# A change to a kernel

A Trainium2 kernel in Tile. Each change is traced through the code before it is run; then its result is given, and at the end why.

## The kernel

This version passes the check below.

~~~python
from contextlib import ExitStack
import concourse.bass as bass
import concourse.tile as tile
from concourse import mybir
from concourse.masks import make_identity
from concourse._compat import with_exitstack
F32 = mybir.dt.float32
BF16 = mybir.dt.bfloat16
F16 = mybir.dt.float16
F32R = mybir.dt.float32r
AF = mybir.ActivationFunctionType
ALU = mybir.AluOpType
AX = mybir.AxisListType
LN_EPS = 1e-5
ATT_EPS = 1e-6
MIN_SCALE = 1e-12
BLK = 16
F16_EXPONENT = 0x7C00
SHORT = 1.0 - 2.0**-13
STEP = 2.0**12
DOWN = 1.0 - 3 * 2.0**-24
@with_exitstack
def kernel_body(
    ctx: ExitStack,
    tc: tile.TileContext,
    x: bass.AP,
    wq: bass.AP,
    bq: bass.AP,
    wk: bass.AP,
    bk: bass.AP,
    wv: bass.AP,
    bv: bass.AP,
    gamma: bass.AP,
    w_gate: bass.AP,
    w_up: bass.AP,
    w_down: bass.AP,
    out: bass.AP,
):
    nc = tc.nc
    B, C, L = x.shape
    FF = w_gate.shape[0]
    P = 128
    T = 2
    GT = T * P
    NG = C // GT
    N = B * NG
    KC = L // P
    NB = FF // 64
    HF = T * FF
    NIC = HF // P
    CB = P // BLK
    NS = NIC + T * L // P
    I32 = mybir.dt.int32
    U16 = mybir.dt.uint16
    ctx.enter_context(tc.manual_schedule())
    const = ctx.enter_context(tc.tile_pool(name="const", bufs=1))
    small = ctx.enter_context(tc.tile_pool(name="small", bufs=3))
    tok = ctx.enter_context(tc.tile_pool(name="tok", bufs=1))
    alg = ctx.enter_context(tc.tile_pool(name="alg", bufs=1))
    ps_tp = ctx.enter_context(tc.tile_pool(name="ps_tp", bufs=2, space=bass.MemoryType.PSUM))
    ps_gu = ctx.enter_context(tc.tile_pool(name="ps_gu", bufs=3, space=bass.MemoryType.PSUM))
    ps_od = ctx.enter_context(tc.tile_pool(name="ps_od", bufs=1, space=bass.MemoryType.PSUM))
    dram = ctx.enter_context(tc.tile_pool(name="dram", bufs=2, space=bass.MemoryType.DRAM))
    ps_at = ctx.enter_context(tc.tile_pool(name="ps_at", bufs=1, space=bass.MemoryType.PSUM))
    ps_gr = ctx.enter_context(tc.tile_pool(name="ps_gr", bufs=1, space=bass.MemoryType.PSUM))
    def group_of(t: bass.AP, n: int) -> bass.AP:
        b, g = divmod(n, NG)
        return t[b, g * GT : (g + 1) * GT, :].rearrange("(p t) d -> p t d", t=T)
    x_sb = {}
    def load_x(n: int):
        if n < N:
            xt = tok.tile([P, T, L], F32, tag="x", name=f"x_{n}", bufs=5)
            nc.sync.dma_start(xt, group_of(x, n))
            x_sb[n] = xt
    x_last = {}
    def reload_x(n: int, tag: str = "xl"):
        if 0 <= n < N:
            x_last[n] = tok.tile([P, T, L], F32, tag=tag, name=f"xl_{n}", bufs=2)
            nc.sync.dma_start(x_last[n], group_of(x, n))
    chunks = [(j0, min(4, NB - j0)) for j0 in range(0, NB, 4)]
    wgu_n = []
    load_x(0)
    for j0, nb in chunks:
        tag, bufs = ("h", 3) if len(wgu_n) < 2 else ("hqt", 1)
        w = tok.tile([P, HF], F32, tag=tag, name=f"wgu_n{j0}", bufs=bufs)
        rows = slice(j0 * 64, (j0 + nb) * 64)
        for p0, part, queue in ((0, w_gate, nc.sync if j0 else nc.scalar), (64, w_up, nc.sync)):
            queue.dma_start(
                w[p0 : p0 + 64, 0 : nb * L].rearrange("p (j k) -> p j k", k=L),
                part[rows, :].rearrange("(j p) k -> p j k", p=64),
            )
        wgu_n.append(w)
        load_x(len(wgu_n))
    wqk_n = const.tile([P, 2, KC, L], F32, tag="wqk_n", name="wqk_n")
    nc.sync.dma_start(wqk_n[:, 0], wq.rearrange("(t p) k -> p t k", p=P))
    nc.sync.dma_start(wqk_n[:, 1], wk.rearrange("(t p) k -> p t k", p=P))
    wv_sb = const.tile([P, KC, L + 2], F32, tag="wv", name="wv_sb")
    for i in range(2):
        o = i * (P + 1)
        nc.sync.dma_start(
            wv_sb[:, :, o : o + P], wv[:, i * P : (i + 1) * P].rearrange("(t p) k -> p t k", p=P)
        )
    bqk_col = const.tile([P, 2 * KC], F32, tag="bqk", name="bqk_col")
    nc.sync.dma_start(bqk_col[:, 0:KC], bq.rearrange("(c p) -> p c", p=P))
    nc.sync.dma_start(bqk_col[:, KC:], bk.rearrange("(c p) -> p c", p=P))
    nc.sync.dma_start(wv_sb[:, :, P], bv.rearrange("(c p) -> p c", p=P))
    gam = const.tile([P, 1], F32, tag="gam", name="gam")
    nc.sync.dma_start(gam, gamma.partition_broadcast(P))
    load_x(4)
    wd_n = tok.tile([P, NS * P], F32, tag="se", name="wd_n", bufs=1)[:, 0:HF]
    nc.sync.dma_start(
        wd_n.rearrange("p (t i) -> p t i", t=KC), w_down.rearrange("(t p) i -> p t i", p=P)
    )
    load_x(5)
    load_x(6)
    ident = const.tile([P, P], F32, tag="ident", name="ident")
    make_identity(nc, ident)
    nc.gpsimd.memset(wv_sb[:, :, L + 1 : L + 2], 1.0)
    xns = []
    for i in range(4):
        xn = const.tile([P, T, L + 1], F32, tag=f"xn{i}", name=f"xn{i}")
        nc.gpsimd.memset(xn[:, :, L : L + 1], 1.0)
        xns.append(xn)
    nc.scalar.activation(small.tile([P, 1], F32, tag="warm", name="warm"), ident[:, 0:1], AF.Silu)
    def largest(sc: bass.AP, src: bass.AP):
        nc.vector.tensor_reduce(
            sc, src.rearrange("p a (n k) -> p a n k", k=BLK), AX.X, ALU.max, apply_absolute_value=True
        )
    def inverse(sc: bass.AP, nm: str, turned=None) -> bass.AP:
        n = sc.shape[1]
        tag = "invw" if turned is None else "inv"
        inv = small.tile([P, NS * CB], F32, tag=tag, name=f"inv_{nm}", bufs=2)[:, 0:n]
        nc.vector.tensor_scalar(sc, sc, 1.0 / 6.0, MIN_SCALE, ALU.mult, ALU.max)
        if turned is None:
            nc.vector.reciprocal(inv, sc)
        else:
            nc.vector.reciprocal(inv.rearrange("p (g b) -> p g b", b=CB), turned)
        return inv
    def over(y: bass.AP, src: bass.AP, inv: bass.AP):
        a, n = src.shape[1], inv.shape[1]
        nc.vector.scalar_tensor_tensor(
            y.rearrange("p (a n k) -> p a n k", a=a, k=BLK),
            src.rearrange("p a (n k) -> p a n k", k=BLK),
            DOWN,
            inv.rearrange("p (a n) -> p a n", a=a).unsqueeze(3).to_broadcast([P, a, n // a, BLK]),
            ALU.mult,
            ALU.mult,
        )
    def scaled(src: bass.AP, y: bass.AP, nm: str, multiplier=nc.vector):
        a = src.shape[1]
        n = y.shape[1] // BLK
        sc = small.tile([P, NIC * CB], F32, tag="sch", name=f"sc_{nm}")[:, 0:n]
        largest(sc, src)
        inv = inverse(sc, nm)
        if multiplier is nc.vector:
            over(y, src, inv)
        else:
            nc.vector.tensor_scalar(inv, inv, DOWN, None, ALU.mult)
            multiplier.tensor_tensor(
                y.rearrange("p (a n k) -> p a n k", a=a, k=BLK),
                src.rearrange("p a (n k) -> p a n k", k=BLK),
                inv.rearrange("p (a n) -> p a n", a=a).unsqueeze(3).to_broadcast([P, a, n // a, BLK]),
                ALU.mult,
            )
        return sc, y, nm
    def short(y: bass.AP, nm: str):
        return short_part(grid_tile(y, nm), y, 0, y.shape[1])
    def grid_tile(y: bass.AP, nm: str):
        return tok.tile([P, NS * P], F16, tag="t", name=f"t_{nm}", bufs=2)[:, 0 : y.shape[1]]
    def short_part(t: bass.AP, y: bass.AP, lo: int, hi: int):
        upper = y.bitcast(BF16).rearrange("p (f two) -> p f two", two=2)[:, :, 1]
        nc.scalar.activation(t[:, lo:hi], upper[:, lo:hi], AF.Copy, scale=1.0 + 2.0**-9)
        return t
    def on_grid(t: bass.AP, nm: str):
        m = tok.tile([P, NS * P], BF16, tag="m", name=f"m_{nm}")[:, 0 : t.shape[1]]
        nc.vector.tensor_scalar(m.bitcast(U16), t.bitcast(U16), F16_EXPONENT, None, ALU.bitwise_and)
        nc.vector.tensor_scalar(m, m.bitcast(F16), 1.0, 96.0, ALU.max, ALU.mult)
        q = t.bitcast(BF16)
        nc.vector.tensor_tensor(q, m, t, ALU.add)
        nc.vector.tensor_tensor(q, q, m, ALU.subtract)
        return q
    def rounded(state, t) -> bass.AP:
        sc, y, nm = state
        q = on_grid(t, nm)
        nc.vector.tensor_tensor(
            y.rearrange("p (n k) -> p n k", k=BLK),
            q.rearrange("p (n k) -> p n k", k=BLK),
            sc.unsqueeze(2).to_broadcast([P, sc.shape[1], BLK]),
            ALU.mult,
        )
        return y
    def inv_sqrt_first(v: bass.AP, nm: str):
        shape = list(v.shape)
        y = small.tile(shape, F32, tag=f"isq_y{shape}", name=f"isq_y_{nm}")
        r = small.tile(shape, F32, tag=f"isq_r{shape}", name=f"isq_r_{nm}")
        nc.vector.tensor_scalar(y.bitcast(I32), v.bitcast(I32), 1, None, ALU.logical_shift_right)
        nc.vector.tensor_scalar(
            y.bitcast(I32), y.bitcast(I32), -1.0, float(0x5F3759DF), ALU.mult, ALU.add
        )
        return y, r
    def inv_sqrt_steps(dst: bass.AP, v: bass.AP, y: bass.AP, r: bass.AP):
        for i in range(3):
            nc.gpsimd.tensor_tensor(r, y, y, ALU.mult)
            nc.gpsimd.tensor_tensor(r, r, v, ALU.mult)
            nc.gpsimd.tensor_scalar(r, r, -0.5, 1.5, ALU.mult, ALU.add)
            nc.gpsimd.tensor_tensor(y if i < 2 else dst, y, r, ALU.mult)
    stats, xnt, xqt, hs, gates = {}, {}, {}, {}, {}
    grams, whole, ready = {}, {}, {}
    def statistics(*ns: int):
        ns = [n for n in ns if n < N]
        if not ns:
            return
        K = T * len(ns)
        mv = small.tile([P, 3 * T, 2], F32, tag="mv", name=f"mv_{ns[0]}")[:, 0:K, :]
        st = small.tile([P, 3 * T, 6], F32, tag="bn", name=f"bn_{ns[0]}", bufs=2)[:, 0:K, :]
        for i, n in enumerate(ns):
            for t in range(T):
                nc.vector.bn_stats(st[:, i * T + t, :], x_sb[n][:, t, :])
        for i in range(K):
            nc.vector.bn_aggr(mv[:, i, :], st[:, i, :])
        ve = small.tile([P, 3 * T], F32, tag="ve", name=f"ve_{ns[0]}", bufs=2)[:, 0:K]
        nc.vector.tensor_scalar(ve, mv[:, :, 1], LN_EPS, None, ALU.add)
        return ns, mv, ve, inv_sqrt_first(ve, f"ln{ns[0]}")
    def deviations(state):
        if state is None:
            return
        ns, mv, ve, first = state
        K = T * len(ns)
        rstd = small.tile([P, 3 * T], F32, tag="rstd", name=f"rstd_{ns[0]}")[:, 0:K]
        shift = small.tile([P, 3 * T], F32, tag="shift", name=f"shift_{ns[0]}")[:, 0:K]
        nc.gpsimd.tensor_scalar(shift, mv[:, :, 0], -1.0, None, ALU.mult)
        inv_sqrt_steps(rstd, ve, *first)
        nc.gpsimd.tensor_tensor(shift, shift, rstd, ALU.mult)
        for i, n in enumerate(ns):
            part = slice(i * T, (i + 1) * T)
            stats[n] = rstd[:, part], shift[:, part]
    def normalize(n: int):
        if n >= N:
            return
        rstd, shift = stats.pop(n)
        for t in range(T):
            nc.scalar.activation(
                xns[n % len(xns)][:, t, 0:L],
                x_sb[n][:, t, :],
                AF.Identity,
                scale=rstd[:, t : t + 1],
                bias=shift[:, t : t + 1],
            )
    def evict(dst: bass.AP, src: bass.AP):
        nc.scalar.copy(dst, src)
    def gram_step(n: int):
        if n >= N:
            return
        b, g = divmod(n, NG)
        if g == 0:
            grams[b] = ps_gr.tile([P, 512], F32, tag="gram", name=f"gram_{b}")
        xn = xns[n % len(xns)]
        for t in range(T):
            for c, o in ((0, 0), (1, L + 1)):
                nc.tensor.matmul(
                    grams[b][:, o : o + L + 1 - c * P],
                    xn[:, t, c * P : (c + 1) * P],
                    xn[:, t, c * P : L + 1],
                    start=(g == 0 and t == 0 and c == 0),
                    stop=(g == NG - 1 and t == T - 1),
                    skip_group_check=True,
                )
    def turn_xn(n: int):
        if n >= N:
            return
        xn = xns[n % len(xns)]
        tp = ps_tp.tile([P, 512], F32, tag="tp", name=f"tp_xn{n}")
        for c in range(KC):
            for t in range(T):
                o = c * GT + t * P
                nc.tensor.transpose(tp[:, o : o + P], xn[:, t, c * P : (c + 1) * P], ident)
        xt = tok.tile([P, KC, GT], F32, tag="xnt", name=f"xnt_{n}", bufs=10)
        evict(xt.rearrange("p c t -> p (c t)"), tp)
        xnt[n] = xt
    def tokens(n: int) -> bass.AP:
        return xns[n % len(xns)][:, :, 0:L]
    def scale_x(n: int):
        y = tok.tile([P, T * L], F32, tag="f", name=f"y_x{n}", bufs=2)
        return scaled(tokens(n), y, f"x{n}")
    HELD = 4
    def turn_xq(n: int, xq: bass.AP):
        tp = ps_tp.tile([P, 512], F32, tag="tp", name=f"tp_xq{n}")
        for o in range(0, T * L, P):
            nc.tensor.transpose(tp[:, o : o + P], xq[:, o : o + P], ident)
        xqt[n] = tok.tile([P, T, KC, P], F32, tag=f"xq{n % 3}", name=f"xqt_{n}", bufs=2)
        evict(xqt[n].rearrange("p t c k -> p (t c k)"), tp)
    scales, spread_sc, turned = {}, {}, {}
    def scale_h(n: int, m: int = N):
        ng = NS if m < N else NIC
        scales[n] = small.tile([P, NS * CB], F32, tag="scs", name=f"scs_{n}", bufs=2)[:, 0 : ng * CB]
        sc = scales[n].rearrange("p (b g) -> p g b", b=CB)
        src = hs.pop(n).rearrange("p (t f) -> p t f", t=T)
        largest(sc[:, 0:NIC, :], src)
        if m < N:
            largest(sc[:, NIC:, :], tokens(m))
        inv = inverse(scales[n], f"h{n}", sc)
        y = tok.tile([P, NS * P], F32, tag="y", name=f"y_h{n}", bufs=1)[:, 0 : ng * P]
        over(y[:, 0:HF], src, inv[:, 0 : NIC * CB])
        if m < N:
            over(y[:, HF:], tokens(m), inv[:, NIC * CB :])
        return y
    def turn_scales(key, tag: str = "se"):
        sc = scales.pop(key)
        n = sc.shape[1]
        tp = ps_tp.tile([P, 512], F32, tag="tp", name=f"tp_sc{key}")
        nc.tensor.transpose(tp[0:n, 0:P], sc, ident)
        st = small.tile([P, P], F32, tag="sct", name=f"sct_{key}", bufs=2)
        evict(st[0:n, :], tp[0:n, 0:P])
        there = dram.tile([NS * CB, P], F32, tag="there", name=f"there_{key}")
        nc.sync.dma_start(there[0:n, :], st[0:n, :])
        most = NS * P if tag == "se" else HF
        se = tok.tile([P, most], F32, tag=tag, name=f"se_{key}", bufs=1 if tag == "se" else 3)[:, 0 : n * BLK]
        nc.sync.dma_start(
            se,
            there[0:n, :]
            .rearrange("(b g) t -> b (g t)", b=CB)
            .unsqueeze(1)
            .to_broadcast([CB, BLK, n * BLK]),
        )
        spread_sc[key] = se
    def turn_q(n: int, q: bass.AP, tag: str = "qt"):
        F = q.shape[1]
        most = NS if tag == "qt" else NIC
        qt = tok.tile([P, most, P], BF16, tag=tag, name=f"qt_{n}", bufs=1 if tag == "qt" else 3)
        nc.sync.dma_start_transpose(qt[:, 0 : F // P, :], q)
        turned[n] = qt.rearrange("p g t -> p (g t)")
    def rescale_x(n: int, key: int):
        f = tok.tile([P, T * L], F32, tag="f", name=f"f_{n}", bufs=2)
        nc.gpsimd.tensor_tensor(f, turned[key][:, HF:], spread_sc[key][:, HF:], ALU.mult)
        return f
    def part(n: int, i: int):
        return tok.tile([P, T * L], F32R, tag=f"xq{i}", name=f"xq{i}_{n}", bufs=2)
    def part_a(n: int, f: bass.AP):
        a = part(n, 0)
        nc.scalar.activation(a, f, AF.Copy, scale=SHORT)
        xqt[n] = [a]
    def part_b(n: int, f: bass.AP):
        b = part(n, 1)
        nc.gpsimd.tensor_tensor(b, f, xqt[n][0].bitcast(F32), ALU.subtract)
        xqt[n].append(b)
    def part_m(n: int):
        a, b = xqt[n]
        m = part(n, 2)
        nc.vector.scalar_tensor_tensor(m, b.bitcast(F32), -STEP, a.bitcast(F32), ALU.mult, ALU.add)
        xqt[n] = [z.rearrange("p (t c k) -> p t c k", t=T, c=KC) for z in (a, b, m)]
    def rescale_h(n: int, lo: int = 0, hi: int = HF):
        if lo == 0:
            ht = tok.tile([P, HF], F32, tag="hqt", name=f"hqt_{n}", bufs=1)
            hqt[n] = ht.rearrange("p (g t) -> p g t", t=P)
        ht = hqt[n].rearrange("p g t -> p (g t)")
        nc.vector.tensor_tensor(ht[:, lo:hi], turned[n][:, lo:hi], spread_sc[n][:, lo:hi], ALU.mult)
        if hi == HF:
            turned.pop(n), spread_sc.pop(n)
    def gu_begin(n: int, t: int, i: int):
        j0, nb = chunks[i]
        if n not in hs:
            hs[n] = tok.tile([P, HF], F32, tag="h", name=f"h_{n}", bufs=3)
        gu = ps_gu.tile([P, 512], F32, tag="gu", name=f"gu_{n}_{t}_{i}")
        if n <= HELD:
            pairs = [(xqt[n][:, t, c, :], wp[i, c][:, 0 : nb * P]) for c in range(KC)]
        else:
            cols = slice(j0 * P, (j0 + nb) * P)
            pairs = [(xqt[n][k][:, t, c, :], wgu[k][:, c, cols]) for k in range(2) for c in range(KC)]
        for k, (x_k, w_k) in enumerate(pairs):
            nc.tensor.matmul(
                gu[:, : nb * P], x_k, w_k, start=(k == 0), stop=(k == len(pairs) - 1), skip_group_check=True
            )
        if n > HELD:
            nc.scalar.activation(gu[:, : nb * P], gu[:, : nb * P], AF.Copy, scale=1.0 + 1.0 / STEP)
        return n, t, i, gu
    def gu_end(state):
        n, t, i, gu = state
        j0, nb = chunks[i]
        if n > HELD:
            cols = slice(j0 * P, (j0 + nb) * P)
            for c in range(KC):
                nc.tensor.matmul(
                    gu[:, : nb * P],
                    xqt[n][2][:, t, c, :],
                    wgu[2][:, c, cols],
                    start=False,
                    stop=(c == KC - 1),
                    skip_group_check=True,
                )
        pair = gu[:, : nb * P].rearrange("p (j s f) -> p j s f", s=2, f=64)
        si = tok.tile([P, 4, 64], F32, tag="si", name=f"si_{n}_{t}_{i}", bufs=3)
        nc.scalar.activation(si[:, :nb, :], pair[:, :, 0, :], AF.Silu)
        up = tok.tile([P, 4, 64], F32, tag="up", name=f"up_{n}_{t}_{i}", bufs=3)
        nc.scalar.copy(up[:, :nb, :], pair[:, :, 1, :])
        o = t * FF + j0 * 64
        nc.gpsimd.tensor_tensor(
            hs[n][:, o : o + nb * 64],
            si[:, :nb, :].rearrange("p j f -> p (j f)"),
            up[:, :nb, :].rearrange("p j f -> p (j f)"),
            ALU.mult,
        )
    def gate_up(n: int, t: int, i: int):
        gu_end(gu_begin(n, t, i))
    hqt, ods = {}, {}
    def down(n: int, part: int, parts: int = 2, banks=None):
        half = NIC // T
        t, i = divmod(part, parts)
        if n not in ods:
            ods[n] = ps_od.tile([P, T, L], F32, tag="od", name=f"dn_{n}")
        size = (half + 1) // parts
        for i in range(i * size, (i + 1) * size):
            nc.tensor.matmul(
                ods[n][:, t, :],
                hqt[n][:, t * half + i, :],
                wdt[:, t * (half + 1) + i, :],
                start=(i == 0),
                stop=(i == half),
            )
    def gate_of(n: int):
        gates[n] = tok.tile([P, T, L], F32, tag="gate", name=f"gate_{n}", bufs=6)
        nc.scalar.activation(gates[n], ods.pop(n), AF.Silu)
        hqt.pop(n)
    zero = alg.tile([P, 512], BF16, tag="zero", name="zero")
    nc.gpsimd.memset(zero, 0.0)
    opened = {}
    def open_bank(pool, tag: str):
        od = pool.tile([P, 512], F32, tag=tag, name=f"zero_{tag}")
        nc.tensor.matmul(od, zero[:, 0:P], zero, start=True, stop=True)
        opened[tag] = od
    def keep_busy(count: int):
        for _ in range(count):
            nc.tensor.matmul(opened["at"], zero[:, 0:P], zero, start=True, stop=True)
    def preset(n: int, pool=ps_at, tag: str = "at"):
        m_b = whole[n // NG][1]
        ready[n] = pool.tile([P, T, L], F32, tag=tag, name=f"at_{n}")
        nc.scalar.copy(ready[n], m_b.unsqueeze(1).to_broadcast([P, T, L]))
    def attend(n: int):
        M = whole[n // NG][0]
        xt = xnt.pop(n)
        for t in range(T):
            for c in range(KC):
                nc.tensor.matmul(
                    ready[n][:, t, :],
                    xt[:, c, t * P : (t + 1) * P],
                    M[:, c, :],
                    start=False,
                    stop=(c == KC - 1),
                    skip_group_check=True,
                )
    def gated(n: int, od):
        nc.vector.tensor_tensor(gates[n], gates[n], od, ALU.mult)
    def finish(n: int, adder):
        if n < 0:
            return
        gate = gates.pop(n)
        adder.tensor_tensor(gate, gate, x_last.pop(n), ALU.add)
        to_store.append((n, gate))
    to_store = []
    def store():
        while to_store:
            n, gate = to_store.pop()
            nc.sync.dma_start(group_of(out, n), gate)
    def spread_rows(dst: bass.AP, t: bass.AP, nm: str):
        ps = ps_tp.tile([P, 512], F32, tag="tp", name=f"pb_{nm}")
        for c in range(KC):
            nc.tensor.transpose(
                ps[:, c * P : (c + 1) * P], t[:, c : c + 1].to_broadcast([P, P]), ident
            )
        evict(dst, ps[:, 0:L])
    def attention(b: int):
        gram = grams[b]
        S = alg.tile([P, KC, L + 1], F32, tag="S", name=f"S_{b}")
        evict(S[:, 0, :], gram[:, 0 : L + 1])
        evict(S[:, 1, P : L + 1], gram[:, L + 1 : L + 2 + P])
        yield
        ps = ps_tp.tile([P, 512], F32, tag="tp", name=f"pS_{b}")
        nc.tensor.transpose(ps[:, 0:P], S[:, 0, P:L], ident)
        evict(S[:, 1, 0:P], ps[:, 0:P])
        u_b = alg.tile([P, L], F32, tag="row", name=f"ub_{b}", bufs=2)
        spread_rows(u_b, S[:, :, L], f"u{b}")
        yield
        n2 = small.tile([P, 2 * KC], F32, tag="n2", name=f"n2_{b}", bufs=1)
        ru = small.tile([P, 2 * KC], F32, tag="ru", name=f"ru_{b}", bufs=1)
        Q = alg.tile([P, KC, L], F32, tag="Q", name=f"Q_{b}")
        yield
        xs = []
        for i, (pool, tag) in enumerate(
            ((ps_tp, "tp"), (ps_tp, "tp"), (ps_gu, "gu"), (ps_od, "od"))
        ):
            ps = pool.tile([P, 512], F32, tag=tag, name=f"px_{b}_{i}")
            for k in range(KC):
                nc.tensor.matmul(
                    ps[:, 0 : L + 1],
                    wqkt[:, k, i * P : (i + 1) * P],
                    S[:, k, :],
                    start=(k == 0),
                    stop=(k == KC - 1),
                )
            xs.append(ps)
        yield
        for i, ps in enumerate(xs):
            s, t = divmod(i, KC)
            prod = alg.tile([P, L], F32, tag="prod", name=f"prod_{b}_{i}")
            nc.vector.scalar_tensor_tensor(
                prod,
                ps[:, 0:L],
                1.0,
                wqk_n[:, s, t, :],
                ALU.mult,
                ALU.mult,
                accum_out=n2[:, i : i + 1],
            )
            nc.vector.tensor_copy(ru[:, i : i + 1], ps[:, L : L + 1])
            if s == 0:
                nc.vector.scalar_tensor_tensor(
                    Q[:, t, :], u_b, bqk_col[:, i : i + 1], ps[:, 0:L], ALU.mult, ALU.add
                )
        r = small.tile([P, 2 * KC], F32, tag="r", name=f"r_{b}", bufs=1)
        nc.vector.tensor_tensor(r, ru, nb_col, ALU.add)
        nc.vector.tensor_tensor(ru, ru, r, ALU.add)
        nc.vector.tensor_tensor(ru, ru, bqk_col, ALU.mult)
        nc.vector.tensor_tensor(n2, n2, ru, ALU.add)
        inv = small.tile([P, 2 * KC], F32, tag="invn", name=f"inv_{b}", bufs=1)
        first = inv_sqrt_first(n2, f"n{b}")
        yield
        yield
        inv_sqrt_steps(inv, n2, *first)
        nc.gpsimd.tensor_tensor(r, r, inv, ALU.mult)
        yield
        for t in range(KC):
            nc.vector.tensor_scalar(Q[:, t, :], Q[:, t, :], inv[:, t : t + 1], None, ALU.mult)
        yield
        ps = ps_tp.tile([P, KC, L], F32, tag="tp", name=f"pq_{b}")
        for k in range(KC):
            for t in range(KC):
                nc.tensor.transpose(
                    ps[:, k, t * P : (t + 1) * P], Q[:, t, k * P : (k + 1) * P], ident
                )
        R = alg.tile([P, KC, L], F32, tag="S", name=f"R_{b}")
        evict(R, ps)
        yield
        yield
        r_b = alg.tile([P, L], F32, tag="row", name=f"rb_{b}", bufs=2)
        spread_rows(r_b, r[:, 0:KC], f"r{b}")
        ps = ps_od.tile([P, KC, L], F32, tag="od", name=f"pa_{b}")
        for c in range(KC):
            j = slice(L + c * P, L + (c + 1) * P)
            for k in range(KC):
                nc.tensor.matmul(
                    ps[:, c, :], wqkt[:, k, j], R[:, k, :], start=(k == 0), stop=(k == KC - 1)
                )
        yield
        G1 = alg.tile([P, KC, L], F32, tag="G1", name=f"G1_{b}")
        for c in range(KC):
            i = KC + c
            nc.vector.scalar_tensor_tensor(
                G1[:, c, :], r_b, bqk_col[:, i : i + 1], ps[:, c, :], ALU.mult, ALU.add
            )
            nc.vector.tensor_scalar(
                G1[:, c, :], G1[:, c, :], inv[:, i : i + 1], 1.0, ALU.mult, ALU.add
            )
        yield
        pts = []
        for t in range(KC):
            ps = ps_tp.tile([P, 512], F32, tag="tp", name=f"pm_{b}_{t}")
            for k in range(KC):
                nc.tensor.matmul(
                    ps[:, 0 : L + 2],
                    G1[:, k, t * P : (t + 1) * P],
                    wv_sb[:, k, :],
                    start=(k == 0),
                    stop=(k == KC - 1),
                )
            pts.append(ps)
        tg = small.tile([P, KC], F32, tag="tg", name=f"tg_{b}", bufs=1)
        for t, ps in enumerate(pts):
            nc.vector.scalar_tensor_tensor(
                tg[:, t : t + 1], r[:, t : t + 1], ATT_EPS, ps[:, L + 1 : L + 2], ALU.mult, ALU.add
            )
        nc.vector.reciprocal(tg, tg)
        nc.vector.tensor_scalar(tg, tg, gam, None, ALU.mult)
        MT = alg.tile([P, KC, L + 1], F32, tag="Q", name=f"MT_{b}")
        for t, ps in enumerate(pts):
            d = slice(t * (P + 1), t * (P + 1) + P)
            rest = slice(0, P + 1) if t else slice(P, L + 1)
            nc.vector.scalar_tensor_tensor(
                MT[:, t, d], ps[:, d], tg[:, t : t + 1], ident, ALU.mult, ALU.add
            )
            nc.vector.tensor_scalar(MT[:, t, rest], ps[:, rest], tg[:, t : t + 1], None, ALU.mult)
        yield
        ps = ps_tp.tile([P, KC, L], F32, tag="tp", name=f"pM_{b}")
        for k in range(KC):
            o = k * (P + 1)
            for t in range(KC):
                nc.tensor.transpose(ps[:, k, t * P : (t + 1) * P], MT[:, t, o : o + P], ident)
        M = alg.tile([P, KC, L], F32, tag="M", name=f"M_{b}", bufs=2)
        evict(M, ps)
        m_b = alg.tile([P, L], F32, tag="mrow", name=f"mb_{b}", bufs=2)
        spread_rows(m_b, MT[:, :, P], f"m{b}")
        whole[b] = M, m_b
    wgu = [const.tile([P, KC, NB * P], F32R, tag=f"wgu{i}", name=f"wgu{i}") for i in range(3)]
    wp = {}
    def scale_gu(i: int, multiplier):
        y = wgu_n[i][:, 0 : chunks[i][1] * L]
        return scaled(y.unsqueeze(1), y, f"gu{i}", multiplier)
    def turn_gu(i: int, wz):
        j0, nb = chunks[i]
        for c in range(KC):
            tp = ps_tp.tile([P, 512], F32, tag="tp", name=f"tp_gu{j0}_{c}")
            for j in range(nb):
                nc.tensor.transpose(
                    tp[:, j * P : (j + 1) * P], wz[:, j * L + c * P : j * L + (c + 1) * P], ident
                )
            wp[i, c] = tok.tile([P, 512], F32, tag="gate", name=f"wp_{i}_{c}", bufs=6)
            evict(wp[i, c][:, : nb * P], tp[:, : nb * P])
    def split_gu(i: int, tag: str = "y"):
        j0, nb = chunks[i]
        cols = slice(j0 * P, (j0 + nb) * P)
        if tag == "y":
            rest = tok.tile([P, NS * P], F32, tag=tag, name=f"rest_{i}", bufs=1)
            rest = [rest[:, c * 512 : c * 512 + nb * P] for c in range(KC)]
        else:
            rest = [tok.tile([P, T * L], F32, tag=tag, name=f"rest_{i}_{c}", bufs=6)[:, 0 : nb * P] for c in range(KC)]
        c_, d_, m_ = ([w[:, c, cols] for c in range(KC)] for w in wgu)
        for c in range(KC):
            nc.scalar.activation(c_[c], wp[i, c][:, 0 : nb * P], AF.Copy, scale=SHORT)
            nc.gpsimd.tensor_tensor(rest[c], wp[i, c][:, 0 : nb * P], c_[c].bitcast(F32), ALU.subtract)
        yield
        for c in range(KC):
            nc.scalar.activation(d_[c], rest[c], AF.Copy, scale=STEP)
            nc.gpsimd.tensor_tensor(rest[c], d_[c].bitcast(F32), c_[c].bitcast(F32), ALU.subtract)
        yield
        for c in range(KC):
            nc.scalar.activation(m_[c], rest[c], AF.Copy, scale=1.0 / STEP)
        yield
    wdt = const.tile([P, NIC + 1, L], F32, tag="wdt", name="wdt")
    def turn_d(wdz):
        half = NIC // T
        H = P // 2
        ends = small.tile([P, KC, P], F32, tag="ends", name="ends", bufs=1)
        w3 = wdz.rearrange("p (t f) -> p t f", t=KC)
        nc.scalar.copy(ends[:, :, 0:H], w3[:, :, FF - H : FF])
        nc.scalar.copy(ends[:, :, H:P], w3[:, :, 0:H])
        nc.gpsimd.memset(wdt[H:P, half, :], 0.0)
        nc.gpsimd.memset(wdt[0:H, half + 1, :], 0.0)
        for i in range(0, NIC - 1, 2):
            tp = ps_tp.tile([P, 512], F32, tag="tp", name=f"tp_d{i}")
            at = [i + k if i + k < half else i + k + 2 for k in range(2)]
            for k in range(2):
                f0 = at[k] * P if at[k] < half else (at[k] - half - 2) * P + H
                for t in range(KC):
                    nc.tensor.transpose(
                        tp[:, k * L + t * P : k * L + (t + 1) * P], w3[:, t, f0 : f0 + P], ident
                    )
            if at[1] == at[0] + 1:
                evict(wdt[:, at[0] : at[0] + 2, :].rearrange("p i n -> p (i n)"), tp)
            else:
                for k in range(2):
                    evict(wdt[:, at[k], :], tp[:, k * L : (k + 1) * L])
            yield
        tp = ps_tp.tile([P, 512], F32, tag="tp", name="tp_d")
        for t in range(KC):
            nc.tensor.transpose(tp[:, t * P : (t + 1) * P], ends[:, t, :], ident)
        evict(wdt[0:H, half, :], tp[0:H, 0:L])
        evict(wdt[H:P, half + 1, :], tp[H:P, 0:L])
        yield
    wqkt = const.tile([P, KC, 2 * L], F32, tag="wqkt", name="wqkt")
    def turn_qk():
        for c in range(KC):
            tp = ps_tp.tile([P, 512], F32, tag="tp", name=f"tp_qk{c}")
            for s in range(2):
                for t in range(KC):
                    o = s * L + t * P
                    nc.tensor.transpose(
                        tp[:, o : o + P], wqk_n[:, s, t, c * P : (c + 1) * P], ident
                    )
            evict(wqkt[:, c, :], tp)
    nb_col = const.tile([P, 2 * KC], F32, tag="nb", name="nb_col")
    def spread_biases():
        nc.gpsimd.tensor_scalar(nb_col, bqk_col, float(C), None, ALU.mult)
    def short_of(state):
        return short(state[1], state[2])
    def pieces(n: int, i: int):
        for t in range(T):
            gate_up(n, t, i)
    open_bank(ps_at, "at")
    deviations(statistics(0))
    w0 = scale_gu(0, nc.vector)
    normalize(0)
    tw = short_of(w0)
    moments = statistics(1)
    s_x = scale_x(0)
    deviations(moments)
    tx = short_of(s_x)
    gram_step(0)
    turn_xn(0)
    keep_busy(9)
    wz = rounded(w0, tw)
    normalize(1)
    xz = rounded(s_x, tx)
    turn_gu(0, wz)
    turn_xq(0, xz)
    w1 = scale_gu(1, nc.gpsimd)
    s_x = scale_x(1)
    moments = statistics(2)
    gate_up(0, 0, 0)
    tx = short_of(s_x)
    tw = short_of(w1)
    gate_up(0, 1, 0)
    deviations(moments)
    gram_step(1)
    turn_xn(1)
    keep_busy(5)
    turn_xq(1, rounded(s_x, tx))
    w2 = scale_gu(2, nc.gpsimd)
    pieces(1, 0)
    wz = rounded(w1, tw)
    normalize(2)
    tw = short_of(w2)
    turn_gu(1, wz)
    moments = statistics(3)
    s_x = scale_x(2)
    deviations(moments)
    tx = short_of(s_x)
    gram_step(2)
    turn_xn(2)
    pieces(0, 1)
    wz = rounded(w2, tw)
    normalize(3)
    pieces(1, 1)
    turn_xq(2, rounded(s_x, tx))
    s_x = scale_x(3)
    tx = short_of(s_x)
    moments = statistics(4, 5, 6)
    pieces(2, 0)
    gram_step(3)
    turn_xn(3)
    xz = rounded(s_x, tx)
    deviations(moments)
    turn_gu(2, wz)
    wd = scaled(wd_n.unsqueeze(1), wd_n, "d")
    pieces(2, 1)
    normalize(4)
    pieces(0, 2)
    td = short_of(wd)
    turn_xq(3, xz)
    s_x = scale_x(4)
    tx = short_of(s_x)
    parts = split_gu(0)
    next(parts)
    pieces(1, 2)
    next(parts)
    wdz = rounded(wd, td)
    turn_qk()
    wd_turns = turn_d(wdz)
    next(parts)
    parts = split_gu(1)
    next(parts)
    pieces(2, 2)
    next(parts)
    load_x(7)
    load_x(8)
    next(parts)
    y_h = scale_h(0)
    normalize(5)
    gate_up(3, 0, 0)
    next(wd_turns)
    next(wd_turns)
    gate_up(3, 1, 0)
    th = short(y_h, "h0")
    next(wd_turns)
    next(wd_turns)
    gram_step(4)
    turn_xn(4)
    for _ in wd_turns:
        pass
    turn_scales(0)
    turn_xq(4, rounded(s_x, tx))
    turn_q(0, on_grid(th, "h0"))
    gate_up(3, 0, 1)
    gate_up(3, 1, 1)
    y_h = scale_h(1, 5)
    th = short(y_h, "h1")
    spread_biases()
    gate_up(3, 0, 2)
    gate_up(3, 1, 2)
    gram_step(5)
    turn_xn(5)
    turn_scales(1)
    rescale_h(0)
    turn_q(1, on_grid(th, "h1"))
    load_x(9)
    normalize(6)
    moments = statistics(7, 8)
    att = None
    def turn():
        if att:
            next(att, None)
    def close(f: int):
        gated(f, ready.pop(f))
        finish(f, nc.gpsimd)
    for s in range(3, N - 1):
        load_x(s + 7)
        reload_x(s - 6)
        f = s - 7
        more_x = s + 3 < N
        parts_x = 4 < s + 2 < N
        pairs = [(s + 1, t, i) for i in range(len(chunks)) for t in range(T)]
        if s % 2:
            deviations(moments)
        turn()
        u0 = gu_begin(*pairs[0])
        if f >= 0:
            preset(f)
        gram_step(s + 3)
        if more_x and (s + 3) % NG == NG - 1:
            att = attention((s + 3) // NG)
        turn()
        y_h = scale_h(s - 1, s + 3)
        th = grid_tile(y_h, f"h{s - 1}")
        u1 = gu_begin(*pairs[1])
        gu_end(u0)
        if s == 3:
            parts = split_gu(2, "gate")
            next(parts)
        u2 = gu_begin(*pairs[2])
        gu_end(u1)
        if parts_x:
            xs = rescale_x(s + 2, s - 2)
        if s == 3:
            next(parts)
            for q in range(2 * T):
                down(0, q)
            gate_of(0)
        if f >= 0:
            attend(f)
        turn_xn(s + 3)
        short_part(th, y_h, 0, FF)
        u3 = gu_begin(*pairs[3])
        gu_end(u2)
        short_part(th, y_h, FF, HF)
        turn()
        rescale_h(s - 2)
        if more_x:
            short_part(th, y_h, HF, NS * P)
        if parts_x:
            part_a(s + 2, xs)
        if f >= 0:
            close(f)
        u4 = gu_begin(*pairs[4])
        gu_end(u3)
        turn_scales(s - 1)
        down(s - 2, 0)
        u5 = gu_begin(*pairs[5])
        gu_end(u4)
        if parts_x:
            part_b(s + 2, xs)
        down(s - 2, 1)
        turn_q(s - 1, on_grid(th, f"h{s - 1}"))
        turn()
        gu_end(u5)
        if s == 3:
            next(parts)
        down(s - 2, 2)
        down(s - 2, 3)
        gate_of(s - 2)
        store()
        if parts_x:
            part_m(s + 2)
        normalize(s + 4)
        if s % 2 == 0:
            moments = statistics(s + 5, s + 6)
        turn()
    n = N - 1
    f = n - 7
    for _ in att:
        pass
    y_h = scale_h(n - 1)
    th = short(y_h, f"h{n - 1}")
    turn_scales(n - 1, "h")
    banks = (ps_at, "at"), (ps_gr, "gram"), (ps_gu, "gu"), (ps_gu, "gu"), (ps_gu, "gu")
    for bank in banks[1:]:
        open_bank(*bank)
    reload_x(f + 1)
    reload_x(f + 2, "f")
    for i in range(f + 3, N):
        x_last[i] = x_sb[i]
    for i in range(5):
        preset(f + i, *banks[i])
    for i in range(5):
        attend(f + i)
    close(f)
    close(f + 1)
    store()
    turn_q(n - 1, on_grid(th, f"h{n - 1}"), "h")
    rescale_h(n - 2)
    y_h = scale_h(n)
    th = short(y_h, f"h{n}")
    preset(f + 5, *banks[0])
    turn_scales(n)
    for q in range(2 * T):
        down(n - 2, q)
    gate_of(n - 2)
    close(f + 2)
    store()
    turn_q(n, on_grid(th, f"h{n}"))
    close(f + 3)
    close(f + 4)
    store()
    rescale_h(n - 1)
    preset(f + 6, *banks[1])
    preset(f + 7, *banks[2])
    attend(f + 5)
    for q in range(2 * T):
        down(n - 1, q)
    gate_of(n - 1)
    close(f + 5)
    store()
    attend(f + 6)
    attend(f + 7)
    rescale_h(n, 0, (NIC // T + 1) * P)
    rescale_h(n, (NIC // T + 1) * P)
    close(f + 6)
    store()
    gate = tok.tile([P, T, L], F32, tag="gate", name=f"gate_{n}", bufs=6)
    for t in range(T):
        for q in range(2):
            down(n, t * 2 + q)
        nc.scalar.activation(gate[:, t, :], ods[n][:, t, :], AF.Silu)
        nc.vector.tensor_tensor(gate[:, t, :], gate[:, t, :], ready[n][:, t, :], ALU.mult)
        nc.vector.tensor_tensor(gate[:, t, :], gate[:, t, :], x_last[n][:, t, :], ALU.add)
        nc.sync.dma_start(group_of(out, n)[:, t, :], gate[:, t, :])
_INS = [
    'L0_attn_x',
    'L0_attn_Wq',
    'L0_attn_bq',
    'L0_attn_Wk',
    'L0_attn_bk',
    'L0_attn_Wv',
    'L0_attn_bv',
    'L0_attn_gamma',
    'L0_ffn_w_gate',
    'L0_ffn_w_up',
    'L0_ffn_w_down',
]
_OUTS = [((4, 2048, 256), 'float32')]
def kernel(**inputs):
    import numpy as _np
    import concourse.bacc as _bacc
    import concourse.tile as _tile
    from concourse import mybir as _mybir
    from concourse.bass_utils import run_bass_kernel_spmd as _run
    nc = _bacc.Bacc("TRN2", target_bir_lowering=False, num_devices=1)
    arrays, args = {}, []
    for name in _INS:
        a = _np.ascontiguousarray(inputs[name])
        arrays[f"in_{name}_dram"] = a
        args.append(nc.dram_tensor(f"in_{name}_dram", a.shape, _mybir.dt.from_np(a.dtype), kind="ExternalInput").ap())
    for i, (shape, dtype) in enumerate(_OUTS):
        dt = _mybir.dt.from_np(_np.dtype(dtype))
        args.append(nc.dram_tensor(f"out_{i}_dram", shape, dt, kind="ExternalOutput").ap())
    with _tile.TileContext(nc) as tc:
        kernel_body(tc, *args)
    r = _run(nc, [arrays], core_ids=[0])
    got = tuple(r.results[0][f"out_{i}_dram"] for i in range(len(_OUTS)))
    return got[0]
~~~

## The check

Each version is built for the chip and then run in the instruction-level simulator with its race detector on. The run must end, and the outputs must be finite and agree with the reference within bounds. A version can fail by a data race, a semaphore race, a deadlock, NaN or inf, wrong values, a read of memory that it has not written, or a refusal by the build. The simulator fills memory that was never written with NaN and refuses most reads of bytes that still belong to an earlier tile. Tile gives a tile its slot at its first write; tiles of one tag take their slots in the order in which the code first writes them, while other ready work may be reordered; a deadlock over slots is found when the kernel is built.

## Change 1, to the kernel above

~~~diff
--- before.py
+++ after.py
@@ -434,19 +434,17 @@
         m_b = whole[n // NG][1]
         ready[n] = pool.tile([P, T, L], F32, tag=tag, name=f"at_{n}")
         nc.scalar.copy(ready[n], m_b.unsqueeze(1).to_broadcast([P, T, L]))
-    def attend(n: int):
+    def attend(n: int, t: int):
         M = whole[n // NG][0]
-        xt = xnt.pop(n)
-        for t in range(T):
-            for c in range(KC):
-                nc.tensor.matmul(
-                    ready[n][:, t, :],
-                    xt[:, c, t * P : (t + 1) * P],
-                    M[:, c, :],
-                    start=False,
-                    stop=(c == KC - 1),
-                    skip_group_check=True,
-                )
+        for c in range(KC):
+            nc.tensor.matmul(
+                ready[n][:, t, :],
+                xnt[n][:, c, t * P : (t + 1) * P],
+                M[:, c, :],
+                start=False,
+                stop=(c == KC - 1),
+                skip_group_check=True,
+            )
     def gated(n: int, od):
         nc.vector.tensor_tensor(gates[n], gates[n], od, ALU.mult)
     def finish(n: int, adder):
@@ -823,6 +821,7 @@
         if s == 3:
             parts = split_gu(2, "gate")
             next(parts)
+        turn_xn(s + 3)
         u2 = gu_begin(*pairs[2])
         gu_end(u1)
         if parts_x:
@@ -833,26 +832,28 @@
                 down(0, q)
             gate_of(0)
         if f >= 0:
-            attend(f)
-        turn_xn(s + 3)
+            attend(f, 0)
         short_part(th, y_h, 0, FF)
         u3 = gu_begin(*pairs[3])
         gu_end(u2)
         short_part(th, y_h, FF, HF)
+        if f >= 0:
+            attend(f, 1)
         turn()
         rescale_h(s - 2)
         if more_x:
             short_part(th, y_h, HF, NS * P)
+        u4 = gu_begin(*pairs[4])
+        gu_end(u3)
         if parts_x:
             part_a(s + 2, xs)
         if f >= 0:
             close(f)
-        u4 = gu_begin(*pairs[4])
-        gu_end(u3)
         turn_scales(s - 1)
-        down(s - 2, 0)
         u5 = gu_begin(*pairs[5])
         gu_end(u4)
+        normalize(s + 4)
+        down(s - 2, 0)
         if parts_x:
             part_b(s + 2, xs)
         down(s - 2, 1)
@@ -867,7 +868,6 @@
         store()
         if parts_x:
             part_m(s + 2)
-        normalize(s + 4)
         if s % 2 == 0:
             moments = statistics(s + 5, s + 6)
         turn()
@@ -888,7 +888,8 @@
     for i in range(5):
         preset(f + i, *banks[i])
     for i in range(5):
-        attend(f + i)
+        attend(f + i, 0)
+        attend(f + i, 1)
     close(f)
     close(f + 1)
     store()
@@ -910,14 +911,17 @@
     rescale_h(n - 1)
     preset(f + 6, *banks[1])
     preset(f + 7, *banks[2])
-    attend(f + 5)
+    attend(f + 5, 0)
+    attend(f + 5, 1)
     for q in range(2 * T):
         down(n - 1, q)
     gate_of(n - 1)
     close(f + 5)
     store()
-    attend(f + 6)
-    attend(f + 7)
+    attend(f + 6, 0)
+    attend(f + 6, 1)
+    attend(f + 7, 0)
+    attend(f + 7, 1)
     rescale_h(n, 0, (NIC // T + 1) * P)
     rescale_h(n, (NIC // T + 1) * P)
     close(f + 6)
~~~

### Trace

1. The hunks in order.
 - `attend(n, t)` now does one half per call. It indexes `xnt[n]` and no longer pops it.
 - `turn_xn(s + 3)` moves up to before `u2`. It touches tags "tp" (2 PSUM bufs) and "xnt" (10 bufs), and reads `xns`.
 - `attend(f, 0)` stands where `attend(f)` stood. `attend(f, 1)` comes after `gu_end(u2)` and the second `short_part`.
 - `u4` and `gu_end(u3)` move ahead of `part_a` and `close(f)`.
 - `normalize(s + 4)` moves from after `part_m` to after `gu_end(u4)`, and `down(s - 2, 0)` comes after it. It touches `xns[s % 4]`, `x_sb` and `stats`.
 - The tail calls both halves of `attend` for each group.

2. Sizes: B=4, C=2048 and L=256 give GT=256, NG=8 and N=32. KC=2 and T=2. `pairs` has six entries, so `chunks` has three. The main loop runs s = 3..30.

3. `attend` arithmetic. For t=0 and t=1 each half accumulates two matmuls with `start=False` into `ready[n][:, t, :]`, onto the copied `m_b`. The operands, and the order within one half, are as before. Dropping the pop leaves a Python entry in the dictionary, and no later line tests whether `xnt` contains it. `x_sb` is likewise never popped while its tag rotates through 5 slots, so a slot's return rests on its accessors rather than on the dictionary. The values agree.

4. Can `attend(f, 0)` run with `ready[f]` unset? `preset(f)` stands near the top of the trip, after `u0`, and is the first writer of that tile. The order is right. `close(f)` reads `ready[f]` after both halves, since `attend(f, 1)` precedes it in the text.

5. Slots of "xnt". The line is `tok.tile([P, KC, GT], F32, tag="xnt", name=f"xnt_{n}", bufs=10)`. Its first write is `evict(xt.rearrange("p c t -> p (c t)"), tp)`, which is `nc.scalar.copy` on ScalarE.
 - Groups 0..3 are turned before the loop, then 4 and 5, and trip s=3 turns 6.
 - Trip s turns s+3: s=4 turns 7, s=5 turns 8, s=6 turns 9. That makes ten tiles, 0..9, and no `attend` has yet run because f = s−7 is negative.
 - Trip s=7 turns group 10, the eleventh tile, and f = 0. All ten slots are held, and xnt_0 is the first that can leave.

6. Question: on trip 7, is xnt_0 finished with before xnt_10 is first written? The old text had `attend(f)` directly before `turn_xn(s + 3)`, so both readers of xnt_0 stood ahead of the writer. In the new text `turn_xn(10)` stands first, and `attend(0, 0)` and `attend(0, 1)` follow it. The copy into xnt_10 therefore needs a slot that only the completion of `attend(0, 1)` can free.

7. Does that wait resolve itself? `ctx.enter_context(tc.manual_schedule())` suggests that the written order is each engine's order. Trip 7 in that order:
 - ScalarE: scale of u0, preset(0), scale of u1, silu and up-copy of u0, then the evict of xnt_10 (waits for the release of xnt_0), then the scale of u2, silu and up-copy of u1, `short_part`, scale of u3, and so on.
 - TensorE: u0 matmuls, gram_step(10), u1 matmuls, last matmuls of u0, transposes of group 10, u2 matmuls, last matmuls of u1, attend(0,0), u3 matmuls, last matmuls of u2, attend(0,1).

8. Follow TensorE. The transposes need a "tp" bank and xns[2], which earlier trips supply. The u2 matmuls need the third "gu" bank, used last by the previous trip's u5 and already drained by ScalarE. The last matmuls of u1 need the scale of u1, which is ahead of the evict. attend(0,0) runs. u3 takes the bank of u0, whose silu and copy are ahead of the evict, so it runs. Next come the last matmuls of u2.

9. In `gu_begin` with n = s+1 = 8 > HELD = 4, the line `nc.scalar.activation(gu[:, : nb * P], gu[:, : nb * P], AF.Copy, scale=1.0 + 1.0 / STEP)` rewrites the bank of u2. `gu_end(u2)` accumulates onto that bank with `start=False`, so it must wait for this activation. The activation stands behind the evict of xnt_10 on ScalarE. The Trainium skill's PSUM page states that the ScalarE queue is strict FIFO, and that matmuls start and complete in program order.

10. The cycle is: evict of xnt_10 → release of xnt_0 → attend(0,1) → last matmuls of u2 ahead of it on TensorE → scale of u2 → evict of xnt_10 ahead of it on ScalarE. Every arc comes from a printed line. It arises at s=7, and nothing on either side has another way out.

11. Could reordering rescue it? Ready work may be moved in general. If the scale of u2, or attend(0,1), were placed ahead of the evict, the cycle would open. Under `manual_schedule` that is not to be expected, and the printed lines do not show such freedom. A read of another tile's bytes is less likely than the cycle, because a tile's release depends on all of its accessors, the late attends included.

12. `normalize(s + 4)` earlier. It writes xns[s % 4], whose last readers were group s's `gram_step`, `turn_xn` and `tokens` on trip s−3. Its `stats[s + 4]` come from `deviations` at the top of odd trips: s=3 yields 7 and 8, s=5 yields 9 and 10. `x_sb[s + 4]` was loaded on trip s−3. No new conflict appears.

13. `u4` ahead of `part_a`. The bank of u4 is the bank of u1, freed by `gu_end(u1)`. `part_a(s + 2)` writes a two-buffer tag "xq0". u4 reads `xqt[s + 1]`, which is the other buffer. `close(f)` shifts by one step and its operands stay ready. This place holds.

14. Tail. The xnt tiles of groups 24..31 are still held there, eight of ten, and no new "xnt" tile is made. The paired calls in the tail repeat the old matmul order exactly.

15. Weighing. The moved `turn_xn` asks for an eleventh "xnt" slot before the only readers that can free one, and the split half of `attend` lies behind a matmul that depends on ScalarE work queued after the blocked copy. The fault is certain in the written order and arises before any output is affected. The forecast is a deadlock over slots, found while the kernel is built, at s=7.

Verdict before the run: it deadlocks (chance of passing: 4 in 100).

### Result

The version deadlocked.

~~~text
DeadlockException: Deadlock detected!
Tile xnt_10_1774 (needed by I-1775, InstTensorCopy from kernel.py::250) is waiting for a slot of tag 'xnt' of pool 'tok' (bufs=10); all of that tag's slots are held by xnt_0_234, xnt_1_352, xnt_2_466, xnt_3_576, xnt_4_813, xnt_5_907, xnt_6_1001, xnt_7_1150, xnt_8_1377, xnt_9_1558.
If the tiles on a line above must be live at the same time, raise bufs= for their tag or give some of them another tag.
  line 966, in kernel: with _tile.TileContext(nc) as tc:
~~~

## Trying a fix

Steps 6 to 10 found it: xnt_10_1774 waits while xnt_0_234 through xnt_9_1558 hold all 10 slots, and the early `turn_xn(s + 3)` set it off. Both halves of `attend` must precede it; placing them around `gu_end(u0)` keeps the early turn and the split.

~~~diff
--- before.py
+++ after.py
@@ -818,5 +818,9 @@
         th = grid_tile(y_h, f"h{s - 1}")
         u1 = gu_begin(*pairs[1])
+        if f >= 0:
+            attend(f, 0)
         gu_end(u0)
+        if f >= 0:
+            attend(f, 1)
         if s == 3:
             parts = split_gu(2, "gate")
@@ -832,12 +836,8 @@
                 down(0, q)
             gate_of(0)
-        if f >= 0:
-            attend(f, 0)
         short_part(th, y_h, 0, FF)
         u3 = gu_begin(*pairs[3])
         gu_end(u2)
         short_part(th, y_h, FF, HF)
-        if f >= 0:
-            attend(f, 1)
         turn()
         rescale_h(s - 2)
~~~

Before the copy into xnt_10, TensorE now needs only the scales of u0 and u1 and `preset(f)`, all ahead of that copy on ScalarE. Both readers of xnt_0 then finish, and ten slots suffice on every trip, with no added SBUF. The remaining risk is a second cycle hidden behind this one, from the moved `u4`, `close(f)`, `normalize` or `down`; the bank and slot orders traced for the first three show none. Chance of passing: 92 in 100.

The patched version passed the check.

The run confirms that the patched version builds and gives correct values in the simulator; it was not run on a chip. The patch cures the fault, giving up the later places of both halves of `attend`. The forecast's "needs only the scales of u0 and u1" is false: TensorE first needs the scale of u1 in `gu_end(u1)`, after the transposes, and it also needs xns[2]. Its "must precede it" is stricter than the traced cycle asks: in that cycle it would be enough for both halves to stand ahead of the last matmuls of u2 on TensorE, but no such order was run. The hunks that move `normalize`, `down` and `u4` had no run of their own.

## Why change 1 failed

A tile takes its slot at its first write, and an old slot returns only after its readers; this comes from the stated check and the code. The rest of the cycle is likely, as the message names only the waiter and the slot holders. Before the change, `attend(f)` stood directly before `turn_xn(s + 3)`, so the readers of the oldest tile came first.

On a chip. The build stops while the instructions are being ordered, so no program exists and nothing reaches a chip.

The trace in hindsight. Steps 5, 6 and 10 decided it. The message settles step 11's doubt about reordering.

Step 12 is false for the first trips: readers "on trip s−3" and `x_sb[s + 4]` "loaded on trip s−3" hold only from s=6. For s=3 to 5 groups 3, 4 and 5 were turned, and groups 7, 8 and 9 loaded, before the loop.

Step 13 says that u4 reads "the other buffer" of tag "xq0". That is false for s=3, where u4 reads `xqt[4]`, which `turn_xq` made with tag "xq1"; its conclusion stands.

Step 2 inferred three chunks from the use of `pairs[5]`, as FF is not printed. The trace named no second fault, and the run of the patched version showed none.

To carry over. When a producer of a rotating tag is moved ahead of its old tile's last readers in a manual schedule, count the live tiles at the first trip that needs one slot more than bufs, and check whether those readers stand behind work that waits on the producer.
